# Ordering of the split attention-times-value matmuls in `values` / `values_end`

A Trainium2 kernel in Tile, reviewed for correctness before it was run.

## The reference

~~~python
import numpy as np
import jax
import jax.numpy as jnp
def _softmax(x, axis=-1):
    return jax.nn.softmax(x, axis=axis)
def _gelu(x):
    return jax.nn.gelu(x, approximate=True)
def _silu(x):
    return jax.nn.silu(x)
def _sigmoid(x):
    return jax.nn.sigmoid(x)
def _layernorm(x, axis=-1, eps=1e-05):
    m = jnp.mean(x, axis=axis, keepdims=True)
    v = jnp.var(x, axis=axis, keepdims=True)
    return (x - m) / jnp.sqrt(v + eps)
def _scatter_add(tgt, idx, src, axis=0):
    return tgt.at[idx].add(src)
def _segment_sum(src, seg, n):
    return jax.ops.segment_sum(src, seg, n)
kernel_name = 'mk_cond_resid_d1_seqx_r2_bb4d94'
def setup_inputs(seed: int=0):
    np.random.seed(seed)
    _w = jnp.asarray
    def _rec_inputs():
        import jax
        import jax.numpy as jnp
        _rk = jax.random.key(seed)
        x = -0.0002928 + 1 * jax.random.normal(jax.random.fold_in(_rk, 1), (64, 128, 512), jnp.float32)
        _lenS = 128 - jax.random.randint(jax.random.fold_in(_rk, 7), (64,), 0, max(1, 128 // 4) + 1, jnp.int32)
        _lenS2 = 128 - jax.random.randint(jax.random.fold_in(_rk, 8), (64,), 0, max(1, 128 // 4) + 1, jnp.int32)
        fside_16xSxS_0 = -5.72187e-05 + 0.999849 * jax.random.normal(jax.random.fold_in(_rk, 11), (16, 128, 128), jnp.float32)
        cond_64 = -0.0265395 + 0.99382 * jax.random.normal(jax.random.fold_in(_rk, 13), (64, 64), jnp.float32)
        _validS = jnp.arange(128)[None, :] < _lenS[:, None]
        _validS2 = jnp.arange(128)[None, :] < _lenS2[:, None]
        _causal = jnp.tril(jnp.ones((128, 128), dtype=bool))
        mask_BxS_bk0 = jnp.logical_not(jnp.broadcast_to(_validS[:, :], (64, 128)))
        return (x, fside_16xSxS_0, cond_64, mask_BxS_bk0)
    x, fside_16xSxS_0, cond_64, mask_BxS_bk0 = _rec_inputs()
    def _L0_cond_setup():
        import jax, jax.numpy as jnp
        import numpy as np
        B, N, DIM, H, DH = (2, 1024, 512, 16, 64)
        INNER = H * DH
        EPS = 1e-05
        def layernorm(x, g):
            mean = jnp.mean(x, axis=-1, keepdims=True)
            var = jnp.var(x, axis=-1, keepdims=True)
            return (x - mean) * jax.lax.rsqrt(var + EPS) * g
        key = jax.random.key(seed)
        ks = jax.random.split(key, 10)
        x = jax.random.normal(ks[0], (B, N, DIM), dtype=jnp.float32)
        attn_bias = jax.random.normal(ks[1], (H, N, N), dtype=jnp.float32)
        mask = jax.random.randint(ks[2], (B, N), 0, 2).astype(bool)
        g_in = jnp.ones((DIM,), dtype=jnp.float32)
        null_attn_bias = jax.random.normal(ks[3], (H,), dtype=jnp.float32)
        null_kv = jax.random.normal(ks[4], (2, DH), dtype=jnp.float32)
        Wq = jax.random.normal(ks[5], (DIM, INNER), dtype=jnp.float32) * 0.02
        Wkv = jax.random.normal(ks[6], (DIM, 2 * DH), dtype=jnp.float32) * 0.02
        Wo = jax.random.normal(ks[7], (INNER, DIM), dtype=jnp.float32) * 0.02
        g_out = jnp.ones((DIM,), dtype=jnp.float32)
        return {'x': x, 'attn_bias': attn_bias, 'mask': mask, 'g_in': g_in, 'null_attn_bias': null_attn_bias, 'null_kv': null_kv, 'Wq': Wq, 'Wkv': Wkv, 'Wo': Wo, 'g_out': g_out}
    _L0_cond_all = _L0_cond_setup()
    _L0_cond_in = {k: v for k, v in _L0_cond_all.items() if k in ('g_in', 'null_attn_bias', 'Wq', 'Wkv', 'Wo', 'g_out')}
    del _L0_cond_all
    return {'x': x, 'fside_16xSxS_0': fside_16xSxS_0, 'cond_64': cond_64, 'mask_BxS_bk0': mask_BxS_bk0, 'L0_cond_g_in': _L0_cond_in['g_in'], 'L0_cond_null_attn_bias': _L0_cond_in['null_attn_bias'], 'L0_cond_Wq': _L0_cond_in['Wq'], 'L0_cond_Wkv': _L0_cond_in['Wkv'], 'L0_cond_Wo': _L0_cond_in['Wo'], 'L0_cond_g_out': _L0_cond_in['g_out']}
def reference(x, fside_16xSxS_0, cond_64, mask_BxS_bk0, L0_cond_g_in, L0_cond_null_attn_bias, L0_cond_Wq, L0_cond_Wkv, L0_cond_Wo, L0_cond_g_out):
    import jax
    import jax.numpy as jnp
    def _L0_cond_ref(x, attn_bias, mask, g_in, null_attn_bias, null_kv, Wq, Wkv, Wo, g_out):
        import jax, jax.numpy as jnp
        import numpy as np
        B, N, DIM, H, DH = (2, 1024, 512, 16, 64)
        INNER = H * DH
        EPS = 1e-05
        def layernorm(x, g):
            mean = jnp.mean(x, axis=-1, keepdims=True)
            var = jnp.var(x, axis=-1, keepdims=True)
            return (x - mean) * jax.lax.rsqrt(var + EPS) * g
        b, n, _ = x.shape
        scale = DH ** (-0.5)
        xn = layernorm(x, g_in)
        q = (xn @ Wq).reshape(b, n, H, DH).transpose(0, 2, 1, 3) * scale
        kv = xn @ Wkv
        k, v = (kv[..., :DH], kv[..., DH:])
        nk = jnp.broadcast_to(null_kv[0], (b, 1, DH))
        nv = jnp.broadcast_to(null_kv[1], (b, 1, DH))
        k = jnp.concatenate([nk, k], axis=1)
        v = jnp.concatenate([nv, v], axis=1)
        sim = jnp.einsum('bhid,bjd->bhij', q, k)
        null_col = jnp.broadcast_to(null_attn_bias[:, None, None], (H, n, 1))
        bias = jnp.concatenate([null_col, attn_bias], axis=-1)
        sim = sim + bias
        neg = -jnp.finfo(sim.dtype).max
        j = n + 1
        causal_mask = jnp.triu(jnp.ones((n, j), dtype=bool), k=j - n + 1)
        sim = jnp.where(causal_mask, neg, sim)
        mask_p = jnp.pad(mask, ((0, 0), (1, 0)), constant_values=True)
        sim = jnp.where(mask_p[:, None, None, :], sim, neg)
        attn = jax.nn.softmax(sim, axis=-1)
        out = jnp.einsum('bhij,bjd->bhid', attn, v)
        out = out.transpose(0, 2, 1, 3).reshape(b, n, INNER)
        out = out @ Wo
        return layernorm(out, g_out)
    x = x + _L0_cond_ref(x, fside_16xSxS_0, mask_BxS_bk0, L0_cond_g_in, L0_cond_null_attn_bias, cond_64, L0_cond_Wq, L0_cond_Wkv, L0_cond_Wo, L0_cond_g_out)
    return x
_drawn_inputs = setup_inputs
def setup_inputs(seed=0):
    import zlib
    import numpy as np
    out = dict(_drawn_inputs(seed))
    spreads = {'L0_cond_g_in': (1.0, 0.2), 'L0_cond_g_out': (1.0, 0.2)}
    factors = {}
    for name, (base, spread) in spreads.items():
        noise = np.random.default_rng([zlib.crc32(name.encode()), seed]).standard_normal(out[name].shape)
        drawn = base * np.exp(spread * noise) if base else spread * noise
        out[name] = jnp.asarray(drawn.astype(out[name].dtype))
    for name, factor in factors.items():
        out[name] = (out[name] * factor).astype(out[name].dtype)
    return out
~~~

## The kernel before

This version failed with a data race:

~~~text
PsumBankConflict: PSUM bank conflict (core 0): PE WRITE(po_56_1_11725) and the earlier PE WRITE(po_56_1_11725) both use PSUM bank 7, partitions 0-31, and nothing orders them: the earlier instruction is PE instruction #4532 and engine PE is only synchronized with PE instructions through #4525. PSUM collision: two Tensor Engine matmuls from different row tiles (stationary operands at SBUF partitions 64 and 0, tiling mode 64x64) write the same PSUM bank quadrant (partitions 0-63 and 0-63) without ordering. The PE array runs different row tiles of one tiling mode concurrently; on trn2 this is NRT error 1004 (PSUM_COLLISION) at 4 or more fp32 columns per matmul and silently wrong sums at 1-2 columns. Order the two with a semaphore wait, or put them on different banks. (neuron-cc's scheduler fences such pairs, in a pass concourse does not run; Tile serializes the accesses to each PSUM bank.)
Prior Instruction I-11732 :  PE Matmult out=[dt.float32@po_56_1_11725_set+256:[[512, 64], [1, 256]]] in=[dt.float32@aTb_117_set+99328:[[1536, 64], [256, 2], [1, 128]], dt.float32@vs_14_10696_set+20480:[[320, 64], [1, 64]]] start_tensor_calc=True stop_tensor_calc=True tile_size=(64, 64) tile_position=(64, 0) 
[cut]
~~~

~~~python
from contextlib import ExitStack
import concourse.bass as bass
import concourse.tile as tile
from concourse import mybir
from concourse.masks import make_identity
from concourse._compat import with_exitstack
FP = mybir.dt.float32
U8 = mybir.dt.uint8
AF = mybir.ActivationFunctionType
ALU = mybir.AluOpType
AX = mybir.AxisListType
PSUM = bass.MemoryType.PSUM
@with_exitstack
def kernel_body(
    ctx: ExitStack,
    tc: tile.TileContext,
    x: bass.AP,
    attn_bias: bass.AP,
    cond: bass.AP,
    mask: bass.AP,
    g_in: bass.AP,
    null_bias: bass.AP,
    w_q: bass.AP,
    w_kv: bass.AP,
    w_o: bass.AP,
    g_out: bass.AP,
    out: bass.AP,
):
    nc = tc.nc
    B, N, DIM = x.shape
    H = attn_bias.shape[0]
    DH = w_kv.shape[1] // 2
    P = 128
    KC = DIM // P
    NC = H // 2
    HC = NC // 2
    GB = 4
    NG = B // GB
    TOK = GB * N
    KVN = 2 * DH + H
    Q = 32
    NQ = P // Q
    NF = NC // 2
    R8 = 2 * NF
    NL = DH
    ROW = 1 + NL + N + 1
    LK, UK = slice(1, 1 + NL), slice(1 + NL, 1 + NL + N)
    assert NQ == GB and NQ == KC
    EPS = 1e-5
    NEG = -1.0e38
    XB = 3
    assert N == P and DH == 64 and TOK == 512
    ctx.enter_context(tc.manual_schedule())
    const = ctx.enter_context(tc.tile_pool(name="const", bufs=1))
    ps_s = ctx.enter_context(tc.tile_pool(name="ps_s", bufs=1, space=PSUM))
    ps_q = ctx.enter_context(tc.tile_pool(name="ps_q", bufs=1, space=PSUM))
    ps_y = ctx.enter_context(tc.tile_pool(name="ps_y", bufs=1, space=PSUM))
    ps_w = ctx.enter_context(tc.tile_pool(name="ps_w", bufs=2, space=PSUM))
    xp = ctx.enter_context(tc.tile_pool(name="xp", bufs=XB))
    rp = ctx.enter_context(tc.tile_pool(name="rp", bufs=2))
    xs, res, m8s = {}, {}, {}
    def load_x(m):
        g, t = divmod(m, GB)
        xs[m] = xp.tile([P, DIM], FP, tag="x", name=f"x_{m}")
        if g < 2:
            nc.sync.dma_start(out=xs[m], in_=x[m])
        else:
            nc.sync.dma_start(
                out=xs[m], in_=x[g * GB : (g + 1) * GB, t * Q : (t + 1) * Q, :]
            )
    def load_res(b):
        res[b] = rp.tile([P, DIM], FP, tag="res", name=f"res_{b}")
        nc.sync.dma_start(out=res[b], in_=x[b])
    gp = ctx.enter_context(tc.tile_pool(name="gp", bufs=2))
    def loads_late(n):
        if 1 <= n and not plain(n - 1):
            load_res(n - 1)
        if 0 <= n and plain(n):
            load_res(n)
        for m in (n + 13, n + 14):
            if m < B and (m > 2 * GB + 2) == (m == n + 14):
                load_x(m)
    def load_mask(g):
        m8s[g] = gp.tile([P, TOK], U8, tag="m8", name=f"m8_{g}")
        nc.sync.dma_start(
            out=m8s[g],
            in_=mask[g * GB : (g + 1) * GB].rearrange("b n -> (b n)").partition_broadcast(P),
        )
    wq = const.tile([P, KC, H * DH], FP, name="wq")
    gin = const.tile([P, KC], FP, name="gin")
    gin8 = const.tile([P, KC], FP, name="gin8")
    wkv = const.tile([P, KC, KVN], FP, name="wkv")
    nkb = const.tile([P, DH], FP, name="nkb")
    nvb = const.tile([P, DH], FP, name="nvb")
    nv2 = const.tile([P, 1], FP, name="nv2")
    nbh = const.tile([P, H], FP, name="nbh")
    biasp = const.tile([P, R8, NL + N], FP, name="biasp")
    wo = const.tile([P, NC, DIM], FP, name="wo")
    gob = const.tile([P, DIM], FP, name="gob")
    wq_r = w_q.rearrange("(kc p) f -> p kc f", p=P)
    for m in range(XB):
        load_x(m)
    xs[XB] = rp.tile([P, DIM], FP, tag="res", name=f"x_{XB}")
    nc.sync.dma_start(out=xs[XB], in_=x[XB])
    nc.scalar.dma_start(out=gin, in_=g_in.rearrange("(kc p) -> p kc", p=P))
    for kc in (2, 0):
        nc.scalar.dma_start(out=wq[:, kc, :], in_=wq_r[:, kc, :])
    for kc in (3, 1):
        nc.sync.dma_start(out=wq[:, kc, :], in_=wq_r[:, kc, :])
    nc.sync.dma_start(out=nkb, in_=cond[0].partition_broadcast(P))
    nc.sync.dma_start(
        out=wkv[:, :, 0 : 2 * DH], in_=w_kv.rearrange("(kc p) f -> p kc f", p=P)
    )
    def load_second():
        nc.sync.dma_start(out=nbh, in_=null_bias.partition_broadcast(P))
        nc.sync.dma_start(out=nvb, in_=cond[1].partition_broadcast(P))
        load_mask(0)
        for m in (4, 5, 6):
            load_x(m)
        load_bias(1)
        for r in range(2):
            nc.sync.dma_start(
                out=nv2[r * DH : (r + 1) * DH, :], in_=cond[1].unsqueeze(1)
            )
    def load_bias(u):
        rows = slice(u * DH, (u + 1) * DH)
        bias_r = attn_bias.rearrange("(u f r) i j -> u r i f j", u=2, r=2)[u]
        for r in range(2):
            rf = slice(r * NF, (r + 1) * NF)
            nc.sync.dma_start(out=biasp[rows, rf, 0:NL], in_=bias_r[r, 0:DH, :, 0:NL])
            nc.sync.dma_start(out=biasp[rows, rf, NL:], in_=bias_r[r, DH:N])
    def causal(u):
        rows = slice(0, P if u else DH)
        for keys, base in ((slice(0, NL), -DH * u), (slice(NL, NL + N), DH - DH * u)):
            nc.gpsimd.affine_select(
                biasp[rows, :, keys],
                biasp[rows, :, keys],
                pattern=[[0, R8], [-1, keys.stop - keys.start]],
                compare_op=ALU.is_ge,
                fill=NEG,
                base=base,
                channel_multiplier=1,
            )
    def load_late():
        nc.sync.dma_start(out=wo, in_=w_o.rearrange("(c p) e -> p c e", p=P))
        nc.sync.dma_start(out=gob, in_=g_out.partition_broadcast(P))
    ident = const.tile([P, P], FP, name="ident")
    make_identity(nc, ident)
    nhalf = const.tile([P, 1], FP, name="nhalf")
    nc.gpsimd.memset(nhalf, -0.5)
    nc.gpsimd.memset(biasp[0:DH], 0.0)
    warm = const.tile([P, 1], FP, name="warm")
    nc.scalar.activation(warm, nhalf, AF.Exp)
    aTb = const.tile([P, 6, R8, Q], FP, name="aTb")
    vnb = const.tile([P, DH + H], FP, name="vnb")
    sp = ctx.enter_context(tc.tile_pool(name="sp", bufs=2))
    bp = ctx.enter_context(tc.tile_pool(name="bp", bufs=2))
    hp = ctx.enter_context(tc.tile_pool(name="hp", bufs=2))
    small = ctx.enter_context(tc.tile_pool(name="small", bufs=4))
    dp = ctx.enter_context(tc.tile_pool(name="dp", bufs=2, space=bass.MemoryType.DRAM))
    xT, qT, kT, vs, nv, mneg = {}, {}, {}, {}, {}, {}
    stats = {}
    def norm_stats(m):
        st = small.tile([P, 6], FP, tag="st", name=f"st_{m}")
        nc.vector.bn_stats(st, xs[m])
        mv = small.tile([P, 2], FP, tag="mv", name=f"mv_{m}")
        nc.vector.bn_aggr(mv, st)
        rstd = small.tile([P, 1], FP, tag="rstd", name=f"rstd_{m}")
        nc.vector.tensor_scalar(rstd, mv[:, 1:2], EPS, None, ALU.add)
        nc.gpsimd.tensor_tensor(rstd, rstd, nhalf, ALU.pow)
        stats[m] = mv, rstd
    def norm_apply(m):
        mv, rstd = stats.pop(m)
        xm = xs[m]
        if m < GB:
            nc.vector.tensor_scalar(
                xm, xm, mv[:, 0:1], rstd, ALU.subtract, ALU.mult
            )
        else:
            nmr = small.tile([P, 1], FP, tag="nmr", name=f"nmr_{m}")
            nc.vector.tensor_scalar(nmr, mv[:, 0:1], rstd, -1.0, ALU.mult, ALU.mult)
            nc.scalar.activation(xm, xm, AF.Identity, bias=nmr, scale=rstd)
    def norm_T(m):
        g, t = divmod(m, GB)
        if t == 0:
            xT[g] = gp.tile([P, GB, KC, N], FP, tag="xT", name=f"xT_{g}")
        xh = xs.pop(m)
        pt = ps_w.tile([P, KC, P], FP, tag="w", name=f"pxT_{m}")
        for kc in range(KC):
            nc.tensor.transpose(pt[:, kc, :], xh[:, kc * P : (kc + 1) * P], ident)
        nc.scalar.copy(xT[g][:, t], pt)
    xbs = {}
    def tokens_T(m):
        g, t = divmod(m, GB)
        if t == 0:
            xbs[g] = hp.tile([P, NQ, KC, NQ, Q], FP, tag="xb", name=f"xb_{g}", bufs=1)
        nc.vector.transpose(
            xbs[g][:, :, :, t, :].rearrange("p j c q -> p c j q"),
            xs.pop(m).rearrange("p (c j k) -> p c j k", c=KC, k=Q),
        )
    xds = {}
    def tokens_out(g):
        xds[g] = dp.tile([P, NQ, KC * NQ * Q], FP, tag="xd", name=f"xd_{g}")
        nc.sync.dma_start(
            out=xds[g], in_=xbs.pop(g).rearrange("p j c t q -> p j (c t q)")
        )
    def tokens_in(g):
        xT[g] = gp.tile([P, GB, KC, N], FP, tag="xT", name=f"xT_{g}")
        xd = xds.pop(g).rearrange("(i p) j e -> j p i e", p=Q)
        for j in range(NQ):
            nc.sync.dma_start(
                out=xT[g][j * Q : (j + 1) * Q].rearrange("p i c n -> p i (c n)"),
                in_=xd[j],
            )
    ktok = {}
    def kv_mm(m, pkv=None):
        g, t = divmod(m, GB)
        if pkv is None:
            pkv = ps_w.tile([P, KVN], FP, tag="w", name=f"pkv_{m}")
        for kc in range(KC):
            nc.tensor.matmul(
                pkv,
                xT[g][:, t, kc, :],
                wkv[:, kc, :],
                start=(kc == 0),
                stop=(kc == KC - 1),
            )
        return pkv
    def kv_out(m, pkv):
        g, t = divmod(m, GB)
        k = bp.tile([P, 2, DH], FP, tag="ktok", name=f"ktok_{m}")
        nc.vector.tensor_copy(k, pkv[:, 0:DH].unsqueeze(1).broadcast_to([P, 2, DH]))
        ktok[m] = k
        if t == 0:
            vs[g] = hp.tile([P, GB, DH + H], FP, tag="vs", name=f"vs_{g}", bufs=3)
        nc.vector.tensor_tensor(vs[g][:, t, :], pkv[:, DH:], vnb, ALU.add)
    def nulls_move(g, ts):
        if ts.start == 0:
            nv[g] = hp.tile([P, GB, DH + H], FP, tag="nv", name=f"nv_{g}")
        lo, hi = slice(0, DH), slice(DH, P)
        n1, n0 = slice(DH, DH + R8), slice(DH + R8, DH + H)
        nc.scalar.copy(nv[g][lo, ts, n1], vs[g][lo, ts, n0])
        nc.scalar.copy(nv[g][hi, ts, n0], vs[g][hi, ts, n1])
        nc.sync.dma_start(
            out=nv[g][hi, ts, 0 : DH + R8], in_=vs[g][lo, ts, 0 : DH + R8]
        )
        nc.sync.dma_start(out=nv[g][lo, ts, n0], in_=vs[g][hi, ts, n0])
    def k_T(m, pk=None):
        if pk is None:
            pk = ps_w.tile([P, N], FP, tag="w", name=f"pkT_{m}")
        nc.tensor.transpose(pk, ktok.pop(m).rearrange("p r d -> p (r d)"), ident)
        return pk
    def kT_out(m, pk):
        kT[m] = hp.tile([P, N], FP, tag="kT", name=f"kT_{m}", bufs=6)
        nc.vector.tensor_copy(kT[m], pk)
    HK, HT, HF = KC // 2, TOK // 2, H * DH // 2
    lo_k, hi_k = slice(0, HK), slice(HK, KC)
    lo_t, hi_t = slice(0, HT), slice(HT, TOK)
    wS = const.tile([P, 3, HK, HF], FP, name="wS")
    a11, a12 = wq[:, lo_k, 0:HF], wq[:, hi_k, 0:HF]
    a21, a22 = wq[:, lo_k, HF:], wq[:, hi_k, HF:]
    s1, s2, s4 = (wS[:, i] for i in range(3))
    s3 = a21
    xS, prod, kept = {}, {}, {}
    def q_tile(g):
        qT[g] = gp.tile([P, NF, GB, 2, 2, DH], FP, tag="qT", name=f"qT_{g}")
    def q_part(g, c, lo=0, hi=GB):
        return qT[g][:, c % NF, lo:hi, :, c // NF, :]
    def q_plain(g, c):
        if c == 0:
            q_tile(g)
        pq = ps_q.tile([P, TOK], FP, tag="ac"[c % 2], name=f"pq_{g}_{c}")
        for kc in (2, 0, 3, 1):
            nc.tensor.matmul(
                pq,
                wq[:, kc, c * P : (c + 1) * P],
                xT[g][:, :, kc, :],
                start=(kc == 2),
                stop=(kc == 1),
            )
        nc.scalar.copy(
            q_part(g, c), pq.rearrange("p (t h i) -> p t h i", t=GB, h=2)
        )
    def weight_sums():
        nc.vector.tensor_tensor(s1, a21, a22, ALU.add)
        nc.vector.tensor_tensor(s2, s1, a11, ALU.subtract)
        nc.vector.tensor_tensor(s4, a12, s2, ALU.subtract)
    def weight_sum_3():
        nc.gpsimd.tensor_tensor(s3, a11, a21, ALU.subtract)
    def token_sum(g, k):
        xS[g, k] = gp.tile([P, GB // 2, HK, N], FP, tag=f"xS{k}", name=f"xS{k}_{g}", bufs=1)
        lo, hi = xT[g][:, 0 : GB // 2], xT[g][:, GB // 2 :]
        b11, b12 = lo[:, :, lo_k], hi[:, :, lo_k]
        b21, b22 = lo[:, :, hi_k], hi[:, :, hi_k]
        p, m = {
            1: (b12, b11),
            2: (b22, xS.get((g, 1))),
            3: (b22, b12),
            4: (b21, xS.get((g, 2))),
        }[k]
        nc.gpsimd.tensor_tensor(xS[g, k], p, m, ALU.subtract)
    def product(g, f, k, pool, tag, start=True):
        if start:
            prod[tag] = pool.tile([P, HT], FP, tag=tag, name=f"p{tag}_{g}_{f}_{k}")
        lo, hi = xT[g][:, 0 : GB // 2], xT[g][:, GB // 2 :]
        t1, t2, t3, t4 = (xS.get((g, i)) for i in range(1, 5))
        w, t = {
            1: (a11, lo[:, :, lo_k]),
            2: (a12, lo[:, :, hi_k]),
            3: (s4, hi[:, :, hi_k]),
            4: (a22, t4),
            5: (s1, t1),
            6: (s2, t2),
            7: (s3, t3),
        }[k]
        for kc in range(HK):
            nc.tensor.matmul(
                prod[tag],
                w[:, kc, f * P : (f + 1) * P],
                t[:, :, kc, :],
                start=(start and kc == 0),
                stop=(kc == HK - 1),
                skip_group_check=not start,
            )
    def keep(tag, name):
        kept[name] = bp.tile([P, HT], FP, tag=f"k{name}", name=f"k{name}", bufs=1)
        nc.scalar.copy(kept[name], prod[tag])
    def q_out(g, c, toks, tag, name=None):
        lo = toks.start // N
        o = q_part(g, c, lo, lo + 2)
        p = prod[tag].rearrange("p (t h i) -> p t h i", t=2, h=2)
        if name is None:
            nc.scalar.copy(o, p)
        else:
            k = kept.pop(name).rearrange("p (t h i) -> p t h i", t=2, h=2)
            nc.vector.tensor_tensor(o, p, k, ALU.add)
    S, nmax, rsum = {}, {}, {}
    def mask_neg(g):
        mneg[g] = gp.tile([P, GB, NL + N], FP, tag="mneg", name=f"mneg_{g}", bufs=1)
        m8 = m8s.pop(g).rearrange("p (t j) -> p t j", t=GB)
        for keys, m in ((slice(0, NL), m8[:, :, 0:NL]), (slice(NL, NL + N), m8)):
            nc.vector.tensor_scalar(
                mneg[g][:, :, keys], m, 0.0, NEG, ALU.is_equal, ALU.mult
            )
    def bias_add(b):
        g, t = divmod(b, GB)
        S[b] = sp.tile([P, R8, ROW], FP, tag="s", name=f"s_{b}")
        nc.gpsimd.tensor_tensor(
            S[b][:, :, 1 : ROW - 1],
            biasp,
            mneg[g][:, t].unsqueeze(1).broadcast_to([P, R8, NL + N]),
            ALU.add,
        )
    def null_copy(b):
        g, t = divmod(b, GB)
        nc.gpsimd.tensor_copy(
            S[b][:, :, 0 : ROW : ROW - 1],
            nv[g][:, t, DH:].rearrange("p (k e) -> p e k", k=2),
        )
    KEYS = LK, UK
    WITH_NULL = slice(0, 1 + NL), slice(1 + NL, ROW)
    def scores(b, hf):
        g, t = divmod(b, GB)
        nk = N if hf == 1 else NL
        ps = ps_s.tile([P, 2, NF, N], FP, tag="s", name=f"ps_{b}_{hf}")
        pv = ps.rearrange("p r f j -> p r (f j)")[:, :, 0 : NF * nk].rearrange(
            "p r (f j) -> p r f j", f=NF
        )
        for f in range(NF):
            for r in range(2):
                rows = slice(r * DH, (r + 1) * DH)
                for u in range(2):
                    nc.tensor.matmul(
                        pv[u * DH : (u + 1) * DH, r, f, :],
                        qT[g][rows, f, t, hf, u],
                        kT[b][rows, 0:nk],
                        start=True,
                        stop=True,
                    )
        pss[b, hf] = pv
    pss = {}
    def scores_add(b, hf):
        sv = S[b][:, :, KEYS[hf]].rearrange("p (r f) j -> p r f j", r=2)
        nc.vector.tensor_tensor(sv, pss.pop((b, hf)), sv, ALU.add)
    def scores_max(b, hf):
        if hf == 0:
            nmax[b] = small.tile([P, 2, R8], FP, tag="nmax", name=f"nmax_{b}")
        nc.vector.tensor_reduce(
            nmax[b][:, hf], S[b][:, :, WITH_NULL[hf]], AX.X, ALU.max, negate=True
        )
    def exps(b, hf, lo=0, hi=R8):
        if hf == 0 and lo == 0:
            rsum[b] = small.tile([P, 2, R8], FP, tag="rsum", name=f"rsum_{b}")
        for k in range(lo, hi):
            row = S[b][:, k, WITH_NULL[hf]]
            nc.scalar.activation(
                row,
                row,
                AF.Exp,
                bias=nmax[b][:, hf, k : k + 1],
                accum_out=rsum[b][:, hf, k : k + 1],
            )
    def exps_half(b, hf):
        exps(b, hf)
        rinv(b, hf)
        scale(b, hf)
    rinvs = {}
    def rinv(b, hf):
        rinvs[b, hf] = small.tile([P, R8], FP, tag="rinv", name=f"rinv_{b}_{hf}")
        nc.vector.reciprocal(rinvs[b, hf], rsum[b][:, hf])
    def scale(b, hf):
        sv = S[b][:, :, KEYS[hf]]
        nc.gpsimd.tensor_tensor(
            sv,
            sv,
            rinvs.pop((b, hf)).unsqueeze(2).broadcast_to([P, R8, sv.shape[2]]),
            ALU.mult,
        )
    oT, ys = {}, {}
    sbs = {}
    B2 = B - 8
    aTbs = [aTb]
    def second_aTb():
        aTb2 = hp.tile([P, 6, R8, Q], FP, tag="xb", name="aTb2", bufs=1)
        nc.gpsimd.memset(aTb2, 0.0)
        aTbs.append(aTb2)
    def aT_of(b):
        return aTbs[b % 2 if b >= B2 else 0]
    def blocks_T(b):
        sb = hp.tile([P, 6, R8, Q], FP, tag="sb", name=f"sb_{b}", bufs=1)
        nc.vector.transpose(
            sb.rearrange("p j e q -> p e j q"),
            S[b][:, :, 1 : ROW - 1].rearrange("p e (j k) -> p e j k", k=Q),
        )
        sbs[b] = sb
    def blocks_move(b, take=None):
        sb = sbs[b] if take == 0 else sbs.pop(b)
        count = 0
        for u in range(2):
            for i in range(2):
                src = slice((2 * u + i) * Q, (2 * u + i + 1) * Q)
                for j in range(3 + i):
                    count += 1
                    if take is not None and count % 2 != take:
                        continue
                    dst = slice(j * Q, (j + 1) * Q)
                    jL = j - 2 * u
                    jU, iU = 2 + j, 2 + 2 * u + i
                    if 0 <= jL <= i:
                        js, is_ = slice(jL, jU + 1, jU - jL), slice(i, iU + 1, iU - i)
                    else:
                        js, is_ = slice(jU, jU + 1), slice(iU, iU + 1)
                    queue = nc.scalar if take == 1 else nc.sync
                    queue.dma_start(
                        out=aT_of(b)[dst, is_].rearrange("p s e q -> p s (e q)"),
                        in_=sb[src, js].rearrange("p s e q -> p s (e q)"),
                    )
    def attn_T_pe(b):
        for r in range(2):
            rf = slice(r * NF, (r + 1) * NF)
            pt = ps_q.tile([P, NF, N], FP, tag="ac"[r], name=f"paT_{b}_{r}")
            for f in range(NF):
                nc.tensor.transpose(pt[:, f, :], S[b][:, r * NF + f, UK], ident)
            to = aT_of(b)[:, 2:, rf, :].rearrange("p s f q -> p f s q")
            pt = pt.rearrange("p f (s q) -> p f s q", q=Q)
            if r == 0:
                nc.vector.tensor_copy(to, pt)
            else:
                nc.scalar.copy(to, pt)
        pt = ps_q.tile([P, R8, DH], FP, tag="a", name=f"paL_{b}")
        for k in range(R8):
            for u in range(2):
                rows = slice(u * DH, (u + 1) * DH)
                nc.tensor.matmul(
                    pt[rows, k, :],
                    S[b][rows, k, LK],
                    ident[rows, rows],
                    start=True,
                    stop=True,
                )
        nc.vector.tensor_copy(
            aT_of(b)[:, 0:2].rearrange("p s e q -> p e s q"),
            pt.rearrange("p e (s q) -> p e s q", q=Q),
        )
    pos = {}
    def value_mm(b, u, half, keys, vals, slots, start=True):
        for r in range(2):
            nc.tensor.matmul(
                pos[b][u][r * DH : (r + 1) * DH, half],
                vals[keys, b % GB, 0:DH],
                aT_of(b)[keys, slots, r * NF : (r + 1) * NF],
                start=start,
                stop=True,
                skip_group_check=not start,
            )
    lo, hi = slice(0, DH), slice(DH, P)
    def values(b, split):
        g = b // GB
        oT[b] = bp.tile([P, NC, N], FP, tag="oT", name=f"oT_{b}")
        pos[b] = [
            ps_w.tile([P, 2, 2, NF, Q], FP, tag="w", name=f"po_{b}_{u}")
            for u in range(2)
        ]
        value_mm(b, 0, 0, lo, vs[g], slice(0, 2))
        value_mm(b, 1, 0, hi, nv[g], slice(0, 2))
        if split:
            value_mm(b, 0, 1, lo, vs[g], slice(2, 4))
            value_mm(b, 1, 1, hi, vs[g], slice(4, 6))
        else:
            value_mm(b, 0, 1, slice(0, P), vs[g], slice(2, 4))
            value_mm(b, 1, 1, slice(0, P), vs[g], slice(4, 6))
    def values_end(b, split):
        g = b // GB
        if split:
            value_mm(b, 1, 1, lo, vs[g], slice(4, 6), start=False)
            value_mm(b, 0, 1, hi, vs[g], slice(2, 4), start=False)
        po = pos.pop(b)
        for u in range(2):
            nc.scalar.activation(
                oT[b][:, u * NF : (u + 1) * NF, :].rearrange(
                    "p f (s q) -> p s f q", q=Q
                ),
                po[u].rearrange("p h i f q -> p (h i) f q"),
                AF.Identity,
                bias=nv2,
            )
    def out_mm(b):
        py = ps_w.tile([P, DIM], FP, tag="w", name=f"py_{b}")
        for c in range(NC):
            nc.tensor.matmul(
                py, oT[b][:, c, :], wo[:, c, :], start=(c == 0), stop=(c == NC - 1)
            )
        ys[b] = py
    HE = DIM // 2
    P_LAST = B - 7
    lo_e, hi_e = slice(0, HE), slice(HE, DIM)
    lo_c, hi_c = slice(0, HC), slice(HC, NC)
    wT = const.tile([P, 4, HC, HE], FP, name="wT")
    e11, e12 = wo[:, lo_c, lo_e], wo[:, lo_c, hi_e]
    e21, e22 = wo[:, hi_c, lo_e], wo[:, hi_c, hi_e]
    yS = {}
    def paired(p):
        return 1 <= p <= P_LAST and p % 2 == 1
    def plain(b):
        return not (paired(b) or paired(b - 1))
    def out_weight_sum(k):
        p, m = ((e12, e11), (e22, wT[:, 0]), (e22, e12), (e21, wT[:, 1]))[k]
        nc.gpsimd.tensor_tensor(wT[:, k], p, m, ALU.subtract)
    def out_sums(p):
        yS[p] = bp.tile([P, HC, N], FP, tag="yS", name=f"yS_{p}", bufs=1)
        h11, h12 = oT[p][:, lo_c], oT[p][:, hi_c]
        h21, h22 = oT[p + 1][:, lo_c], oT[p + 1][:, hi_c]
        nc.gpsimd.tensor_tensor(yS[p], h21, h22, ALU.add)
        nc.gpsimd.tensor_tensor(h21, h11, h21, ALU.subtract)
        nc.gpsimd.tensor_tensor(h11, yS[p], h11, ALU.subtract)
        nc.gpsimd.tensor_tensor(h12, h12, h11, ALU.subtract)
    def out_product(p, k, pool, tag, start=True):
        key = "y" + tag
        if start:
            prod[key] = pool.tile([P, HE], FP, tag=tag, name=f"py{tag}_{p}_{k}")
        a, b = oT[p], oT[p + 1] if p + 1 in oT else None
        h, w = {
            1: lambda: (a[:, lo_c], e11),
            2: lambda: (a[:, hi_c], e21),
            3: lambda: (a[:, hi_c], e22),
            4: lambda: (b[:, hi_c], wT[:, 3]),
            5: lambda: (yS[p], wT[:, 0]),
            6: lambda: (a[:, lo_c], wT[:, 1]),
            7: lambda: (b[:, lo_c], wT[:, 2]),
        }[k]()
        for c in range(HC):
            nc.tensor.matmul(
                prod[key],
                h[:, c, :],
                w[:, c, :],
                start=(start and c == 0),
                stop=(c == HC - 1),
                skip_group_check=not start,
            )
    def out_keep(tag, name, slot):
        kept[name] = bp.tile([P, HE], FP, tag=f"k{slot}", name=f"k{name}", bufs=1)
        if name == "yu2":
            nc.vector.tensor_copy(kept[name], prod["y" + tag])
        else:
            nc.scalar.copy(kept[name], prod["y" + tag])
    def out_part(b, e, tag, name=None):
        if b not in ys:
            ys[b] = hp.tile([P, DIM], FP, tag="y", name=f"y_{b}", bufs=3)
        o = ys[b][:, lo_e if e == 0 else hi_e]
        if name is None:
            nc.scalar.copy(o, prod["y" + tag])
        else:
            nc.vector.tensor_tensor(o, prod["y" + tag], kept.pop(name), ALU.add)
    yn = {}
    def pair_stats(b):
        st = small.tile([P, 6], FP, tag="st", name=f"sto_{b}")
        nc.vector.bn_stats(st, ys[b])
        mv = small.tile([P, 2], FP, tag="mvo", name=f"mvo_{b}")
        nc.vector.bn_aggr(mv, st)
        rstd = small.tile([P, 1], FP, tag="rstdo", name=f"rstdo_{b}")
        nc.vector.tensor_scalar(rstd, mv[:, 1:2], EPS, None, ALU.add)
        yn[b] = mv, rstd
    def pair_pow(b):
        nc.gpsimd.tensor_tensor(yn[b][1], yn[b][1], nhalf, ALU.pow)
    def pair_norm(b):
        mv, rstd = yn.pop(b)
        nmr = small.tile([P, 1], FP, tag="nmro", name=f"nmro_{b}")
        nc.vector.tensor_scalar(nmr, mv[:, 0:1], rstd, -1.0, ALU.mult, ALU.mult)
        yn[b] = ps_y.tile([P, DIM], FP, tag="Y", name=f"yn_{b}")
        nc.scalar.activation(yn[b], ys[b], AF.Identity, bias=nmr, scale=rstd)
    def pair_residual(b):
        z = yn.pop(b)
        nc.vector.tensor_tensor(z, z, gob, ALU.mult)
        nc.vector.tensor_tensor(ys[b], z, res.pop(b), ALU.add)
    def out_stats(b):
        st = small.tile([P, 6], FP, tag="st", name=f"sto_{b}")
        nc.vector.bn_stats(st, ys[b])
        mv = small.tile([P, 2], FP, tag="mvo", name=f"mvo_{b}")
        nc.vector.bn_aggr(mv, st)
        rstd = small.tile([P, 1], FP, tag="rstdo", name=f"rstdo_{b}")
        nc.vector.tensor_scalar(rstd, mv[:, 1:2], EPS, None, ALU.add)
        nc.gpsimd.tensor_tensor(rstd, rstd, nhalf, ALU.pow)
        y = hp.tile([P, DIM], FP, tag="y", name=f"y_{b}", bufs=3)
        nc.vector.scalar_tensor_tensor(
            y, ys.pop(b), mv[:, 0:1], gob, ALU.subtract, ALU.mult
        )
        if b == B - 1:
            nc.vector.scalar_tensor_tensor(y, y, rstd, res.pop(b), ALU.mult, ALU.add)
        else:
            yr[b] = y, rstd
        ys[b] = y
    yr = {}
    def residual(b):
        y, rstd = yr.pop(b)
        nc.scalar.activation(y, y, AF.Copy, scale=rstd)
        nc.gpsimd.tensor_tensor(y, y, res.pop(b), ALU.add)
    def store(b):
        nc.sync.dma_start(out=out[b], in_=ys.pop(b))
    def weights_q(kc):
        if kc < 2:
            nc.vector.tensor_scalar(
                wq[:, kc, :], wq[:, kc, :], gin8[:, kc : kc + 1], None, ALU.mult
            )
        else:
            nc.scalar.activation(
                wq[:, kc, :], wq[:, kc, :], AF.Copy, scale=gin8[:, kc : kc + 1]
            )
    prods = {}
    def null_order(out, heads):
        for u in range(2):
            nc.vector.tensor_copy(
                out[:, (1 - u) * R8 : (2 - u) * R8].rearrange("p (r f) -> p r f", r=2),
                heads[:, u * R8 : (u + 1) * R8].rearrange("p (f r) -> p r f", r=2),
            )
    def weights_kv_prod(kc):
        prods[kc] = sp.tile([P, H, DH], FP, tag="s", name=f"prod_{kc}")
        nc.gpsimd.tensor_tensor(
            prods[kc],
            wq[:, kc, :].rearrange("p (h d) -> p h d", d=DH),
            nkb.unsqueeze(1).broadcast_to([P, H, DH]),
            ALU.mult,
        )
    def weights_kv(kc):
        nc.vector.tensor_scalar(
            wkv[:, kc, 0 : 2 * DH], wkv[:, kc, 0 : 2 * DH], gin[:, kc : kc + 1], None, ALU.mult
        )
        nq = small.tile([P, H], FP, tag="nq", name=f"nq_{kc}")
        nc.vector.tensor_reduce(nq, prods.pop(kc), AX.X, ALU.add)
        null_order(wkv[:, kc, 2 * DH :], nq)
    def step(n):
        def ok(b, end=B):
            return 0 <= b < end
        qg, part = divmod(n + 6, GB)
        mkv, mk, mb = n + 6, n + 5, n + 11
        mns = [m for m in (n + 10, n + 12) if ok(m) and (m >= 2 * GB) == (m == n + 12)]
        q, f = ok(qg, NG), part
        last_g, last_f = divmod(n + 5, GB)
        fast, last = q and qg > 0, 0 < last_g < NG
        p12, p4, p5673 = n - 1, n - 3, n - 2
        first, third, second = paired(p12), paired(p4), paired(p5673)
        one = ok(n - 1) and plain(n - 1)
        fill = n <= 0
        soft = ok(n + 1) and not fill
        if part == 0 and ok(qg + 1, NG) and n + 6 >= 0:
            load_mask(qg + 1)
        if second:
            out_sums(p5673)
        elif ok(n + 2) and n >= 0:
            bias_add(n + 2)
            null_copy(n + 2)
        if third:
            pair_pow(p4)
        for m in mns:
            norm_stats(m)
        if fast and f == 0 and fill:
            for k in range(1, 5):
                token_sum(qg, k)
            if n == -2:
                weight_sum_3()
        if n == -4:
            bias_add(0)
            bias_add(1)
        if ok(n + 2) and n < 0:
            null_copy(n + 2)
        if third:
            out_product(p4, 4, ps_y, "X", start=False)
        if one:
            out_mm(n - 1)
            out_stats(n - 1)
        if fast:
            if f == 0:
                q_tile(qg)
            if n % 2:
                product(qg, f, 2, ps_w, "w")
        if last:
            product(last_g, last_f, 4, ps_q, "a", start=False)
        if soft:
            exps(n + 1, 0, 0, 4)
        if third:
            out_part(p4 + 1, 0, "X")
        if last:
            q_out(last_g, HC + last_f, lo_t, "a")
            product(last_g, last_f, 3, ps_q, "c", start=False)
            q_out(last_g, last_f, hi_t, "c", "u2")
        if third:
            pair_stats(p4 + 1)
        if 2 * GB <= mb < B:
            tokens_T(mb)
            if (mb + 1) % GB == 0:
                tokens_out(mb // GB)
        if (n + 7) % GB == 0 and 2 <= (n + 7) // GB < NG:
            tokens_in((n + 7) // GB)
        if soft:
            exps(n + 1, 0, 4)
            rinv(n + 1, 0)
            scale(n + 1, 0)
        if third:
            pair_pow(p4 + 1)
        if fast and f == 0 and not fill:
            for k in range(1, 3):
                token_sum(qg, k)
        if second and ok(n + 2):
            bias_add(n + 2)
            null_copy(n + 2)
        if ok(n + 1) and fill:
            exps_half(n + 1, 0)
        if part == 3 and ok(n + 3):
            nulls_move((n + 3) // GB, slice(0, GB - 1))
        if part == 0 and ok(n + 2):
            nulls_move((n + 2) // GB, slice(GB - 1, GB))
        if first:
            out_product(p12, 1, ps_y, "X")
        if fast and n % 2 == 0:
            product(qg, f, 2, ps_w, "w")
        elif q and not fast:
            q_plain(qg, 2 * f)
        if soft:
            exps(n + 1, 1, 0, 2)
        if third:
            pair_norm(p4)
            pair_residual(p4)
        if second:
            out_product(p5673, 5, ps_y, "Y")
            out_keep("Y", "yp5", "u3")
        if first:
            out_keep("X", "yp1", "p1")
            out_product(p12, 2, ps_w, "w")
            out_part(p12, 0, "w", "yp1")
        if soft:
            exps(n + 1, 1, 2, 4)
        if soft and not second:
            exps(n + 1, 1, 4, 6)
        if fast:
            product(qg, f, 1, ps_q, "a")
            keep("a", "p1")
            if n == 0:
                blocks_move(0, take=1)
            q_out(qg, f, lo_t, "w", "p1")
        if soft and not second:
            exps(n + 1, 1, 6)
            rinv(n + 1, 1)
            scale(n + 1, 1)
        if third:
            pair_norm(p4 + 1)
        if second:
            out_product(p5673, 6, ps_y, "X", start=False)
            out_keep("X", "yu2", "yu2")
        if soft and second:
            exps(n + 1, 1, 4)
            rinv(n + 1, 1)
            scale(n + 1, 1)
        for m in mns:
            norm_apply(m)
        if fast and f == 0 and not fill:
            for k in range(3, 5):
                token_sum(qg, k)
        if fast:
            product(qg, f, 5, ps_q, "c")
        if second:
            out_product(p5673, 7, ps_y, "X", start=False)
            out_part(p5673 + 1, 1, "X", "yp5")
            out_product(p5673, 3, ps_y, "Y", start=False)
            if part == 3 and q:
                mask_neg(qg)
            out_part(p5673, 1, "Y", "yu2")
        if ok(n + 1) and fill:
            exps(n + 1, 1)
        if one:
            residual(n - 1)
        if ok(n + 2):
            scores(n + 2, 0)
            scores_add(n + 2, 0)
            if ok(n + 1) and fill:
                rinv(n + 1, 1)
                scale(n + 1, 1)
        if third:
            pair_residual(p4 + 1)
        if soft and n + 1 < B - 2:
            blocks_T(n + 1)
        if ok(n + 2):
            scores_max(n + 2, 0)
        if n == 0:
            blocks_T(1)
        if n == B - 2:
            attn_T_pe(n)
        split = ok(n + 2)
        if ok(n):
            values(n, split)
        elif fast:
            product(qg, f, 6, ps_q, "a", start=False)
            keep("a", "u2")
        if n + 1 in sbs:
            blocks_move(n + 1)
        if ok(n + 2):
            scores(n + 2, 1)
            scores_add(n + 2, 1)
            scores_max(n + 2, 1)
        if ok(n):
            values_end(n, split)
        if fast and ok(n):
            product(qg, f, 6, ps_q, "a", start=False)
            keep("a", "u2")
        elif q and not fast:
            q_plain(qg, 2 * f + 1)
        if n + 10 < 2 * GB:
            norm_T(n + 10)
        if ok(mkv) and mkv >= GB - 1:
            pk = ps_w.tile([P, KVN + N], FP, tag="w", name=f"pk_{mkv}")
            k_T(mk, pk[:, KVN:])
            kv_mm(mkv, pk[:, 0:KVN])
        if one:
            store(n - 1)
        if third:
            store(p4)
            store(p4 + 1)
        loads_late(n)
        if fast:
            product(qg, f, 7, ps_q, "a", start=False)
            keep("a", "u3")
            q_out(qg, HC + f, hi_t, "c", "u3")
        if second:
            pair_stats(p5673)
        if ok(mkv) and mkv >= GB - 1:
            kT_out(mk, pk[:, KVN:])
            kv_out(mkv, pk[:, 0:KVN])
        if ok(mk) and not ok(mkv):
            kT_out(mk, k_T(mk))
        if n == -1:
            blocks_T(0)
            blocks_move(0, take=0)
        if 0 <= n < 4:
            out_weight_sum(n)
        if n == B2 - 2:
            second_aTb()
        if n == -4:
            for m in range(GB - 1):
                kv_out(m, kv_mm(m))
                if m:
                    kT_out(m - 1, k_T(m - 1))
        if part == 3 and 0 < qg < NG and not second:
            mask_neg(qg)
    def keep_busy(k):
        pb = ps_s.tile([P, P], FP, tag="s", name="busy")
        for _ in range(k):
            nc.tensor.matmul(pb, ident, ident, start=True, stop=True)
    nc.vector.tensor_scalar(gin8, gin, DH**-0.5, None, ALU.mult)
    norm_stats(0)
    norm_stats(1)
    norm_apply(0)
    norm_T(0)
    norm_stats(2)
    norm_apply(1)
    norm_T(1)
    norm_stats(3)
    norm_apply(2)
    norm_T(2)
    keep_busy(8)
    norm_apply(3)
    norm_T(3)
    keep_busy(10)
    load_second()
    weights_q(2)
    weights_q(0)
    weights_q(3)
    weights_q(1)
    nc.gpsimd.memset(aTb, 0.0)
    for kc in range(2):
        weights_kv_prod(kc)
    nc.vector.tensor_scalar(vnb[:, 0:DH], nvb, -1.0, None, ALU.mult)
    null_order(vnb[:, DH:], nbh)
    causal(1)
    load_bias(0)
    for n in range(-6, B - 1):
        step(n)
        if n == -6:
            for kc in range(2):
                weights_kv(kc)
            for kc in range(2, KC):
                weights_kv_prod(kc)
            load_late()
        if n == -5:
            for kc in range(2, KC):
                weights_kv(kc)
            causal(0)
            mask_neg(0)
            weight_sums()
    load_res(B - 1)
    attn_T_pe(B - 1)
    values(B - 1, False)
    values_end(B - 1, False)
    out_mm(B - 2)
    out_stats(B - 2)
    residual(B - 2)
    store(B - 2)
    out_mm(B - 1)
    out_stats(B - 1)
    store(B - 1)
_INS = [
    "x",
    "fside_16xSxS_0",
    "cond_64",
    "mask_BxS_bk0",
    "L0_cond_g_in",
    "L0_cond_null_attn_bias",
    "L0_cond_Wq",
    "L0_cond_Wkv",
    "L0_cond_Wo",
    "L0_cond_g_out",
]
_OUTS = [((64, 128, 512), "float32")]
def kernel(**inputs):
    import numpy as _np
    import concourse.bacc as _bacc
    import concourse.tile as _tile
    from concourse import mybir as _mybir
    from concourse.bass_utils import run_bass_kernel_spmd as _run
    nc = _bacc.Bacc("TRN2", target_bir_lowering=False, num_devices=1)
    arrays, args = {}, []
    for name in _INS:
        a = _np.ascontiguousarray(inputs[name])
        arrays[f"in_{name}_dram"] = a
        args.append(nc.dram_tensor(f"in_{name}_dram", a.shape, _mybir.dt.from_np(a.dtype), kind="ExternalInput").ap())
    for i, (shape, dtype) in enumerate(_OUTS):
        dt = _mybir.dt.from_np(_np.dtype(dtype))
        args.append(nc.dram_tensor(f"out_{i}_dram", shape, dt, kind="ExternalOutput").ap())
    with _tile.TileContext(nc) as tc:
        kernel_body(tc, *args)
    r = _run(nc, [arrays], core_ids=[0])
    got = tuple(r.results[0][f"out_{i}_dram"] for i in range(len(_OUTS)))
    return got[0]
~~~

## The change

With `split`, each value product over 128 keys is done as two 64-row matmuls. One half is issued in `values` and the other is accumulated in `values_end`, after the next scores, so that the two row halves of the PE array work side by side on different banks. The change adds a one-column Vector copy, `done`, out of `pos[b][1]` after the first halves. The accumulating matmuls then have to wait for that read, and so for the first halves, before another row tile writes the same PSUM bank.

~~~diff
--- before.py
+++ after.py
@@ -505,8 +505,10 @@
         value_mm(b, 1, 0, hi, nv[g], slice(0, 2))
         if split:
             value_mm(b, 0, 1, lo, vs[g], slice(2, 4))
             value_mm(b, 1, 1, hi, vs[g], slice(4, 6))
+            done = small.tile([P, 1], FP, tag="done", name=f"done_{b}")
+            nc.vector.tensor_copy(done, pos[b][1][:, 1, 0, 0, 0:1])
         else:
             value_mm(b, 0, 1, slice(0, P), vs[g], slice(2, 4))
             value_mm(b, 1, 1, slice(0, P), vs[g], slice(4, 6))
     def values_end(b, split):
~~~

## The check

The check is the build for the chip, then a run in the instruction-level simulator with its race detector on. The run must end, and the outputs must be finite and agree with the reference within bounds. The ways it can end:

A. it passes
B. a data race: two accesses to the same memory (SBUF, PSUM or DRAM) that nothing orders, a PSUM bank conflict among them
C. a semaphore race: a wait that different increments can meet, or an increment or clear that is not ordered with a wait and can change what the wait sees
D. deadlock or hang: instructions wait on each other for ever, whether the build finds the cycle, the simulator stops, or the run times out
E. NaN or inf turns up in an output or on the way
F. wrong values: finite, but they differ from the reference by more than the check allows
G. a read of memory that was never written or still holds another tile's data, or an access out of bounds
H. the build refuses the kernel: no space, an operand or instruction that the hardware rules do not allow, or a check of the builder such as low-precision accumulation
I. the chip stops the program with an error

## The review, before the run

**The reported PSUM conflict.** `values` issues eight matmuls after the scores: half 0 of both tiles, then `(0,1,lo)`, then `(1,1,hi)`. If the scores end at PE #4525, `(1,1,hi)` with r=0 is #4532, which matches the report.

The new copy reads `pos[b][1][:, 1, 0, 0, 0:1]` on all 128 partitions, so the Vector engine waits for r=0 and r=1, through #4533. `values_end` begins with `value_mm(b, 1, 1, lo, ..., start=False)`, which writes the bytes just read, so PE waits for the copy. The later `(0,1,hi)` follows on PE and so is also ordered after `(0,1,lo)`, #4530 and #4531. The pair is closed for every split `b`.

**The copy itself.**
- Its source column was written by the start matmuls on both partition halves, so it is not an unwritten read.
- `done` costs four small slots. A count of the SBUF pools gives about 211,000 bytes against about 212,800, so it fits.
- There is no cycle. PE runs values, then `scores(n+2,1)`, then `values_end`; Vector runs `done`, then `scores_add(n+2,1)`.

**Accumulation bits.** `start=True` on half 1 clears the bits of half 0, but half 0 is already complete and nothing is added to it. The `start=False` matmuls hit columns whose bits are set. This agrees with the Trainium skill's PSUM page.

**Unsplit tail, b = 62 and 63.** A 64-row and a 128-row matmul share a bank there, but these are different tiling modes, and the detector's message concerns row tiles of one mode.

**The `aTb` buffer, which deserves the least trust.** The order inside `step(n)` is:
- `values(n, split)`
- `if n + 1 in sbs: blocks_move(n + 1)`
- `scores(n + 2, 1)`
- `values_end(n, split)`

`values_end(n)` still reads `aT_of(n)[lo, 4:6]` and `aT_of(n)[hi, 2:4]`. `blocks_move(n + 1)` writes into `aT_of(n + 1)`. `aT_of` returns `aTbs[b % 2 if b >= B2 else 0]` with `B2 = 56`, so for n = 0 to 55 both calls name the same `aTb`. At n = 55, block 56 also goes to `aTbs[0]`.

The blocks moved cover the regions still to be read. For u=1, j=0 and 1 go to partitions 0–63, slots 4 and 5. For u=0, j=2 and 3 go to partitions 64–127, slots 2 and 3; only the causal zero at i=0, j=3 is skipped.

Tile follows the written order. The DMAs wait for the reads in `values(n)`, and `values_end(n)` then waits for the DMAs. Everything is ordered, so no race is reported, but the matmuls multiply batch n's values by batch n+1's attention weights.

The old failure supports this. It first appeared at b=56, exactly where blocks n+1 go to the other buffer (57 to `aTb2`). Below 56, the wait on `blocks_move(n+1)` inside `values_end(n)` was what ordered the two PE writes, and that wait exists because the matmul reads what the DMA has just written.

**Size of the error.** For batches 0 to 55, queries 64–127 take half of their keys' weights from the next batch, in every head. The final layernorm brings the result to order one, so the error is also of order one in half the rows of 56 of the 64 batches. The values stay finite, because the foreign weights are ordinary softmax weights.

For b = 56 to 61 the two buffers alternate, so those batches are safe. For b = 62 and 63, `attn_T_pe` fills the buffer and the read is unsplit.

**Other buffers.** `aTb2` takes the `xb` slot at n=54, after the last `tokens_out` at n=52, and is zeroed first. The scores put r=0 and r=1 in separate banks. `attn_T_pe` writes its two row tiles to disjoint partitions.

Chances: A 3%, B 4%, C 0.5%, D 1%, E 0.5%, F 89%, G 0.5%, H 1%, I 0.5%.

Forecast: F

## The result

The version gave wrong values.

~~~text
output 0 (64, 128, 512): relative error 1.954e-01 (under 2e-2 is asked for); farthest at (37, 122, 465): -1.0637950897216797 for 5.736867427825928
~~~

## The repair

A later version passed the same check. Against the failing version:

~~~diff
--- before.py
+++ after.py
@@ -815,6 +815,11 @@
             if ok(n + 1) and fill:
                 rinv(n + 1, 1)
                 scale(n + 1, 1)
+        if n == B - 2:
+            attn_T_pe(n)
+        split = ok(n + 2)
+        if ok(n):
+            values(n, split)
         if third:
             pair_residual(p4 + 1)
         if soft and n + 1 < B - 2:
@@ -823,22 +828,17 @@
             scores_max(n + 2, 0)
         if n == 0:
             blocks_T(1)
-        if n == B - 2:
-            attn_T_pe(n)
-        split = ok(n + 2)
-        if ok(n):
-            values(n, split)
-        elif fast:
+        if not ok(n) and fast:
             product(qg, f, 6, ps_q, "a", start=False)
             keep("a", "u2")
-        if n + 1 in sbs:
-            blocks_move(n + 1)
         if ok(n + 2):
             scores(n + 2, 1)
             scores_add(n + 2, 1)
             scores_max(n + 2, 1)
         if ok(n):
             values_end(n, split)
+        if n + 1 in sbs:
+            blocks_move(n + 1)
         if fast and ok(n):
             product(qg, f, 6, ps_q, "a", start=False)
             keep("a", "u2")
~~~

## Which parts matter

Each of these was run through the same check:

- only the part of the repair at lines 818 to 818 (from `if third:`) of the failing version: gave wrong values, as before
- only the part of the repair at lines 842 to 842 (from `if fast and ok(n):`) of the failing version: gave wrong values, as before
- the repair without its part at lines 826 to 835 (from `if n == B - 2:`) of the failing version: gave wrong values, as before
- the repair without its part at lines 842 to 842 (from `if fast and ok(n):`) of the failing version: gave wrong values, as before

## Why

**The fault.** In `step(n)` the failing version runs, in this order:

- `values(n, split)`
- `if n + 1 in sbs:` / `blocks_move(n + 1)`
- `scores(n + 2, 1)`, `scores_add` and `scores_max`
- `values_end(n, split)`

With `split` true, the half-1 product of batch n is unfinished after `values`. `values_end` still has to read `aT_of(n)` on `lo` partitions, slots 4 and 5, and on `hi` partitions, slots 2 and 3.

`blocks_move(n + 1)` writes attention blocks into `aT_of(n + 1)`. By `return aTbs[b % 2 if b >= B2 else 0]` with `B2 = B - 8` = 56, both calls name the same buffer for n = 0 to 55. At n = 55, batch 56 is even and also maps to `aTbs[0]`. From n = 56 the two alternate.

**What is overwritten.** For u=1, blocks j=0 and 1 go to partitions 0–63, slots 4 and 5. For u=0, blocks j=2 and 3 go to partitions 64–127, slots 2 and 3. The one block not moved, j=3 at i=0, is a causal zero. The weights still needed are therefore replaced before they are read.

The accesses are ordered as written: `values`, then the DMAs, then `values_end`. No race is reported, and batch n's values are multiplied by batch n+1's weights. Queries 64–127 of batches 0 to 55 take half their keys that way. The reported element (37, 122, 465) lies in that region, and the values stay finite.

The change under review did not introduce this order. The earlier version has it too, but the failure reported for it was the PSUM conflict. The added `done` copy is followed by a run whose reported failure is no longer that conflict.

**The repair.** It deletes the early `blocks_move(n + 1)` and puts it after `values_end(n, split)`, so wherever the two batches share a buffer (n = 0 to 55) the DMAs write after batch n's last read. This is a cure, not a silencing: the matmuls now get the right operand.

The runs of parts agree:

- The late call alone (842) fails. The early call remains and pops `sbs`, so the late one finds nothing to do.
- The repair without 826–835 fails, because the early call stays.
- The repair without 842 fails, because the blocks of batches 1 to 61 are then never moved (62 and 63 are filled by `attn_T_pe`).
- The 818 insertion alone fails. It adds an earlier `values` and leaves the early move in place.

Moving `attn_T_pe`, `split` and `values` ahead of `pair_residual`, `blocks_T` and `scores_max` does not touch the fault by the code. It places the `done` copy earlier in the Vector order. `if not ok(n) and fast:` is only the old `elif fast:` rewritten.

**Not settled.** No run moves `blocks_move` alone. By the code that should be enough for the values; not run. Lines 826–835 were tested as one block, so the runs do not separate removing `values` from removing the move. Whether the repaired order still needs `done` was also not run; the repair leaves it in.

## On a chip

The chip would give wrong values as well, because the wrong batch's weights reach the matmul through accesses that are ordered as written, and nothing in this fault raises an error. This rests on the order of calls in the code and on `aT_of`; no run on a chip is shown.

## The review in hindsight

The review was right, and the step that decided it was the comparison of buffers across the call order. It listed `values`, `blocks_move`, `scores`, `values_end`, evaluated `aT_of` for n and n+1, and found "for n = 0 to 55 both calls name the same `aTb`". It then matched the moved blocks against the slots still to be read.

It also used the old report well. The conflict at b=56 falls on the first trip where the next batch's blocks go to the other buffer. That fits the account that for smaller b the DMA wait had ordered the two matmuls.

One estimate was loose. The review said the error is "also of order one" in half the rows of 56 batches, while the run gave 1.954e-01 overall, though the farthest element is off by about 6.8. `bias_add` adds the same `biasp` for every batch, so the next batch's weights may resemble the right ones. The review did not weigh this. It did not alter the verdict, since the bound is 2e-2.

## What to carry to other kernels

When one product is split into an early and a late half, list every operand the late half still reads, and check that no refill of that buffer is issued between the two. Automatic ordering keeps the dependencies it tracks in the order written (the old report shows a pair of same-bank matmuls it left unordered); it does not notice that the written order replaces data still needed. When a refill is moved, check also which other accesses its wait had been ordering. When buffers alternate only for some trips, evaluate the index on both sides of the switch, and ask why an earlier race report begins at exactly that trip.
